# A change to a kernel

A Trainium2 kernel in raw Bass. Each change is traced through the code before it is run; then its result is given, and at the end why.

## The inputs

From the reference program:

~~~python
kernel_name = 'mk_cond_seq_d4_seqx_r4_77bd22'
~~~

The reference program's inputs, by name, type and shape:

~~~text
x: float32 [32, 256, 288]
cond_1152: float32 [32, 288]
L0_cond_w_mod: float32 [288, 1728]
L0_cond_b_mod: float32 [1728]
L0_cond_w_qkv: float32 [288, 864]
L0_cond_b_qkv: float32 [864]
L0_cond_g_q: float32 [18]
L0_cond_g_k: float32 [18]
L0_cond_w_proj: float32 [288, 288]
L0_cond_b_proj: float32 [288]
L0_cond_w1: float32 [288, 1152]
L0_cond_b1: float32 [1152]
L0_cond_w2: float32 [1152, 288]
L0_cond_b2: float32 [288]
L1_cond_qkv_w: float32 [288, 864]
L1_cond_qkv_b: float32 [864]
L1_cond_out_w: float32 [288, 288]
L1_cond_out_b: float32 [288]
L1_cond_w1: float32 [288, 1152]
L1_cond_b1: float32 [1152]
L1_cond_w2: float32 [1152, 288]
L1_cond_b2: float32 [288]
L1_cond_ada_w: float32 [288, 1728]
L1_cond_ada_b: float32 [1728]
L2_cond_w_qkv: float32 [288, 864]
L2_cond_b_qkv: float32 [864]
L2_cond_w_proj: float32 [288, 288]
L2_cond_b_proj: float32 [288]
L2_cond_qn_g: float32 [18]
L2_cond_qn_b: float32 [18]
L2_cond_kn_g: float32 [18]
L2_cond_kn_b: float32 [18]
L2_cond_w1: float32 [288, 1152]
L2_cond_b1: float32 [1152]
L2_cond_w2: float32 [1152, 288]
L2_cond_b2: float32 [288]
L2_cond_w_ada: float32 [288, 1728]
L2_cond_b_ada: float32 [1728]
L3_cond_P: float32 [288, 64]
L3_cond_W: float32 [2016, 288]
L3_cond_b: float32 [2016]
~~~

## The kernel

This version passes the check below. Parts that the changes do not touch are left out, as marked.

~~~python
from contextlib import ExitStack
import numpy as np
import concourse.bass as bass
from concourse import mybir
F32 = mybir.dt.float32
F32R = mybir.dt.float32r
I32 = mybir.dt.int32
ALU = mybir.AluOpType
ACT = mybir.ActivationFunctionType
AX = mybir.AxisListType
B, T, D = 32, 256, 288
H, HD = 16, 18
F = 4 * D
LAYERS = 3
P = 128
NT = T // P
# ... lines 17 to 31 stand in the diff
    r_e=16, r_T=2, r_x=2, r_z=1, r_zs=1, r_y=1, r_ys=1, r_o=2, r_x3=2,
)
def upto(name, run, k):
    return run * PER_RUN[name] + k
def build(nc, t):
    with ExitStack() as ctx:
        def sb(name, shape, dt=F32, at=ctx):
            return at.enter_context(nc.sbuf_tensor(name, shape, dt))
        def ps(name, shape):
            return ctx.enter_context(nc.psum_tensor(name, shape, F32))
        def sem(name):
            return ctx.enter_context(nc.semaphore(name))
        s = {name: sem(name) for name in PER_RUN}
        def wait(eng, name, run, k):
            value = upto(name, run, k)
            if not (isinstance(value, int) and value <= 0):
                eng.wait_ge(s[name], value)
        S = ps("S", [P, 4, 512])
        ABANK = [ps("A0", [P, 512]), ps("A1", [P, 512])]
        MBANK = [ps("M0", [P, 512]), ps("M1", [P, 512])]
        ident = sb("ident", [P, P])
# ... lines 53 to 60 left out
        wqkv = [sb(f"wqkv_{h}", [KP, KC, 3 * D], F32R) for h in ("hi", "lo")]
        wo = [sb(f"wo_{h}", [KP, KC, D], F32R) for h in ("hi", "lo")]
        w1 = [sb(f"w1_{h}", [KP, KC, F], F32R) for h in ("hi", "lo")]
        w2 = [sb(f"w2_{h}", [P, FM, D], F32R) for h in ("hi", "lo")]
        bqkv = sb("bqkv", [P, 3 * D])
        gam = sb("gam", [P, 2 * HD])
        bet = sb("bet", [P, 2 * HD])
# ... lines 68 to 75 left out
        amod = sb("amod", [KP, 6])
        oraw = sb("oraw", [P, 4, T])
# ... lines 78 to 90 stand in the diff
        on = flat[:, 4 * NT * D:5 * NT * D].rearrange("p (t d) -> p t d", t=NT)
# ... lines 92 to 98 stand in the diff
        veA = sb("veA", [P, NT])
        sm = sb("sm", [P, 64])
        nv = sb("nv", [P, 64])
        na = sb("na", [P, 64])
        ny = sb("ny", [P, 64])
# ... lines 104 to 134 left out
        set_done = sem("set_done")
# ... lines 136 to 149 left out
        V_RING = 2
# ... lines 151 to 154 left out
        def load_m(sp, layer, cs):
            for c in cs:
                ap, rows, cols, _ = m_chunks(layer)[c]
                if c >= V_RING:
                    sp.wait_ge(v_lo, layer * NCH + c - V_RING + 1)
                to = vst[c % V_RING][0:rows, 0:cols]
                if len(ap.shape) == 3:
                    to = to.rearrange("p (k n) -> p k n", k=ap.shape[1])
# ... lines 163 to 169 left out
        def high_m(act, layer, cs):
            for c in cs:
                _, rows, cols, to = m_chunks(layer)[c]
                act.wait_ge(v_in[c % V_RING], 16 * (layer * NCH // V_RING + c // V_RING + 1))
                act.activation(to[0], vst[c % V_RING][0:rows, 0:cols], ACT.Identity).then_inc(v_hi, 1)
        def low_m(pool, layer, cs):
            for c in cs:
                _, rows, cols, to = m_chunks(layer)[c]
# ... lines 178 to 185 left out
        def center(dve, columns, rows):
            by_head = columns.rearrange("p (h d) -> p h d", d=HD)
# ... lines 188 to 204 left out
        for layer in range(LAYERS):
# ... lines 206 to 209 left out
            rot = layer == LAYERS - 1
            eps = QK_EPS[layer]
            early = (0,) if eps is None else (0, 1)
            w = t[layer]
            def qk_run(n):
# ... lines 215 to 221 stand in the diff
                slot(None, None, first)
                slot(first, None, first + 1)
                slot(first + 1, first, first + 2)
                with eng.Fori(start, last - 1) as n:
# ... lines 226 to 235 left out
            with ExitStack() as lc:
                block = lc.enter_context(nc.Block())
                @block.sync
                def _(sp):
# ... lines 240 to 278 left out
                    for to, ap in parameter_loads:
                        sp.dma_start(to, ap).then_inc(p_in, 16)
                    load_m(sp, layer, range(V_RING))
                    slots(sp, slot)
                    sp.wait_ge(s["m_out"], upto("m_out", last, 0))
# ... lines 284 to 295 stand in the diff
                    def M_mod(n):
                        wait(pool, "m_xf", n, 0)
                        pool.tensor_copy(mmod[:, :], modT[:, layer, 6:12, bass.ds(n - first, 1)].rearrange("p c b -> p (c b)")).then_inc(s["m_mod"], 1)
                    def A_rstd(n):
# ... lines 300 to 302 left out
                        pool.tensor_scalar(veA[:, :], mvA[:, :, 1], 1.0, 1e-6, ALU.mult, ALU.add).then_inc(s["a_ve"], 1)
# ... lines 304 to 378 left out
                def _(act):
# ... lines 380 to 390 left out
                    def M_gelu(n, f):
                        wait(act, "m_h", n, f + 1)
                        if f == 0:
                            wait(act, "m_xl", n, 1)
                        if f >= 2:
                            wait(act, "m_hl", n, f - 1)
                        for i in range(min(2, FM - 2 * f)):
                            op = act.activation(hf[:, f % 2, i * T:(i + 1) * T], MBANK[f % 2][:, i * T:(i + 1) * T],
                                                ACT.Gelu if rot else ACT.Gelu_apprx_tanh, bias=b1T[:, 2 * f + i:2 * f + i + 1])
                        op.then_inc(s["m_hf"], 1)
# ... lines 401 to 442 stand in the diff
                        wait(act, "a_nT", n, 2)
                        act.activation(oh[:, 2, :], ABANK[1][0:KP, 0:T], ACT.Identity).then_inc(s["a_oh"], 1)
                    def R_x(n):
                        b = n - first
                        wait(act, "r_T", b, 1)
                        act.activation(xf2[:, 0:2, :].rearrange("p m c -> p (m c)"), MBANK[1][0:KP, :], ACT.Identity).then_inc(s["r_x"], 1)
                        wait(act, "r_T", b, 2)
                        act.activation(xf2[:, 2, :], MBANK[0][0:KP, 0:T], ACT.Identity).then_inc(s["r_x"], 1)
                    def R_z(n):
                        wait(act, "r_z", n - first, 1)
                        act.activation(zT[:, :], MBANK[1][0:ROT, 0:T], ACT.Identity).then_inc(s["r_zs"], 1)
                    def R_y(n):
                        wait(act, "r_y", n - first, 1)
                        act.activation(yT[:, :], MBANK[0][0:ROT, 0:T], ACT.Identity).then_inc(s["r_ys"], 1)
                    def slot(a, m, p):
# ... lines 458 to 464 left out
                            M_xf(m)
# ... lines 466 to 497 stand in the diff
                        elif rot and m is not None:
                            R_x(m)
                            R_z(m)
                            R_y(m)
                        if a is not None and m is None:
                            high_m(act, layer, (NCH - 1,))
                        if a is not None:
                            load_table(a, 1, ACT.Gelu if rot else ACT.Gelu_apprx_tanh)
                            A_ohi(a)
                    slots(act, slot)
# ... lines 508 to 514 stand in the diff
                    def own(op):
                        op.then_inc(dve_step, 1)
                        state["k"] += 1
                        dve.wait_ge(dve_step, state["from"] + state["k"])
# ... lines 519 to 555 left out
                    def A_xf(n, c):
# ... lines 557 to 561 left out
                        dve.tensor_scalar(xf[:, c, :], MBANK[1][0:KP, (c % 2) * T:(c % 2 + 1) * T], amod[:, 3 + c:4 + c],
                                          amod[:, c:c + 1], ALU.mult, ALU.add).then_inc(s["a_xf"], 1)
                    def A_xl(n):
                        wait(dve, "a_qkv", n, 0)
                        wait(dve, "a_xh", n, 1)
                        dve.tensor_tensor(xl[:, :, :], xf, xh[:, :, :].bitcast(F32), ALU.subtract).then_inc(s["a_xl"], 1)
                    def M_xl(n):
                        wait(dve, "m_h", n, 0)
                        wait(dve, "m_xh", n, 3)
                        dve.tensor_tensor(xl2[:, :, :], xf2, xh2[:, :, :].bitcast(F32), ALU.subtract).then_inc(s["m_xl"], 1)
# ... lines 572 to 583 stand in the diff
                    def A_heads_sum(n):
                        wait(dve, "a_sq", qk_run(n), 1)
                        own(dve.tensor_reduce(nv[:, :], sq.rearrange("p (g d) -> p g d", d=HD), AX.X, ALU.add))
                    def A_heads_rstd(n):
                        own(dve.tensor_scalar(nv[:, :], nv[:, :], 1.0 / HD, eps, ALU.mult, ALU.add))
                        own(dve.tensor_scalar(ny[:, :].bitcast(I32), nv[:, :].bitcast(I32), 1, None, ALU.logical_shift_right))
                        own(dve.tensor_scalar(ny[:, :].bitcast(I32), ny[:, :].bitcast(I32), -1.0, float(NEWTON_MAGIC), ALU.mult, ALU.add))
                        for _ in range(3):
                            own(dve.scalar_tensor_tensor(out=na[:, :], in0=ny[:, :], scalar=-0.5, in1=ny[:, :], op0=ALU.mult, op1=ALU.mult))
# ... lines 593 to 633 stand in the diff
                        dve.tensor_tensor(hl[:, 2 * f:2 * f + m, :].rearrange("p m c -> p (m c)"), hf[:, f % 2, 0:m * T],
                                          hh[:, 2 * f:2 * f + m, :].rearrange("p m c -> p (m c)").bitcast(F32),
                                          ALU.subtract).then_inc(s["m_hl"], 1)
                    def A_max(n, p):
                        wait(dve, "a_S", n, p + 1)
                        if p == 0:
                            wait(dve, "a_nm", n, 0)
                        r = 2 * (p % 2)
# ... lines 642 to 656 stand in the diff
                        wait(dve, "a_pv", n, 2 * i + 2)
                        dve.tensor_copy(oraw[:, 2 * i:2 * i + 2, :].rearrange("p m c -> p (m c)"), ABANK[i][:, :]).then_inc(s["a_o"], 1)
                    def A_out(n):
                        for i in range(NT):
                            wait(dve, "a_oT", n, i + 1)
# ... lines 662 to 672 left out
                        dve.tensor_tensor(ol[:, 2, :], ABANK[1][0:KP, 0:T], oh[:, 2, :].bitcast(F32), ALU.subtract).then_inc(s["a_ol"], 1)
# ... lines 674 to 699 left out
                    def slot(a, m, p):
# ... lines 701 to 710 left out
                        if m is not None:
# ... lines 712 to 718 stand in the diff
                                dve.wait_ge(v_lo, NCH * (layer + 1))
                            M_norm(m)
                        if a is not None:
                            A_qkv(a, (3, 4))
                            if eps is not None:
                                A_heads_sum(a)
# ... lines 725 to 732 stand in the diff
                            wait(dve, "a_pr", last, 0)
                            low_a(dve, layer + 1)
                        if m is not None:
# ... lines 736 to 764 stand in the diff
                            low_a(dve, layer)
                        if m is not None and rot:
# ... lines 767 to 796 left out
                def _(pe):
# ... lines 798 to 810 left out
                    def A_turn(n, m, part):
                        if part == 0:
                            wait(pe, "a_xn", n, 2)
                            if m is not None:
                                wait(pe, "m_x2", m, 1)
                        else:
                            wait(pe, "a_xf", n, 2)
                        for c in ((0, 1), (2,))[part]:
                            for i in range(NT):
                                op = pe.transpose(MBANK[1][0:KP, (c % 2) * T + i * P:(c % 2) * T + (i + 1) * P],
                                                  xn[:, i, c * KP:(c + 1) * KP], ident[:, :])
                        op.then_inc(s["a_xT"], 1)
                    def A_qkv(n, fills):
                        if fills[0] == 0:
                            wait(pe, "a_xl", n, 1)
                        for f in fills:
                            i, part = (f // 2, f % 2) if f < 4 else (f - 4, 2)
                            if f == 0:
                                wait(pe, "a_ex", n, -1)
                            elif f == 2:
                                wait(pe, "a_ex", n, 0)
                            elif f >= 4:
                                wait(pe, "a_qkvd", n, f - 3)
# ... lines 834 to 908 stand in the diff
                            if i == 0:
                                wait(pe, "a_o", n, 2)
                            for j in range(4):
                                op = pe.transpose(ABANK[i][:, j * P:(j + 1) * P], oraw[:, j, i * P:(i + 1) * P], ident[:, :])
                            op.then_inc(s["a_oT"], 1)
                    def A_turn_n(n):
                        wait(pe, "a_on", n, 2)
# ... lines 916 to 974 left out
                    def R_turn(n, p=None):
                        wait(pe, "m_x2", n, 2)
                        if p is not None:
                            wait(pe, "a_xf", p, 3)
                        turn3(xo, MBANK[::-1], "r_T", n)
                    def R_z(n):
                        wait(pe, "r_x", n - first, 2)
                        for k in range(KC):
                            op = pe.matmul(MBANK[1][0:ROT, 0:T], U[:, k, :], xf2[:, k, :], start=(k == 0), stop=(k == KC - 1))
                        op.then_inc(s["r_z"], 1)
                    def R_y(n):
                        wait(pe, "r_zs", n - first, 1)
                        wait(pe, "r_e", n - first, 16)
                        constant_wait(pe)
                        pe.matmul(MBANK[0][0:ROT, 0:T], eb[:, :], zT[:, :], start=True, stop=True).then_inc(s["r_y"], 1)
# ... lines 990 to 993 left out
                    def slot(a, m, p):
                        def down(i, lo, hi):
                            if m is not None and hi > lo:
                                M_down(m, i, lo, hi)
# ... lines 998 to 1024 left out
                        if eps is not None:
                            here = 18 if rot else 12
                            down(0, 0, here)
                            fills = [lambda f=f: down(0, here + (27 - here) * f // 5, here + (27 - here) * (f + 1) // 5) for f in range(5)]
                            if rot:
                                down(1, 0, 9)
                        elif m is not None:
                            fills = [lambda f=f: M_up(m, f) for f in range(2, 5)] + [lambda: down(0, 0, 12), lambda: down(0, 12, 27)]
# ... lines 1033 to 1092 stand in the diff
    HB = B // 2
    with ExitStack() as ctx:
        def sb(name, shape, dt=F32):
            return ctx.enter_context(nc.sbuf_tensor(name, shape, dt))
# ... lines 1097 to 1102 left out
        WJ = 16
# ... lines 1104 to 1115 left out
        after = sb("after", [P, ROT])
# ... lines 1117 to 1183 left out
        def _(pool):
            made = [0]
            def own(op):
                op.then_inc(const, 1)
                made[0] += 1
                pool.wait_ge(const, made[0])
            def keep(tile, rows, op, value, step=1, tilestep=-1):
                view = tile[rows[0]:rows[1], :]
                own(pool.affine_select(out=view, in_=view, compare_op=op, fill=value, base=0,
                                       pattern=[[tilestep, view.shape[1]]], channel_multiplier=step))
# ... lines 1194 to 1245 left out
        def _(dve):
# ... lines 1247 to 1249 left out
            def basis_step(j):
                count = [0]
                def own(op):
                    op.then_inc(g_step, 1)
                    count[0] += 1
                    dve.wait_ge(g_step, j * GS + count[0])
# ... lines 1256 to 1293 left out
            for c in range(NJ):
# ... lines 1295 to 1297 left out
                for h in range(2):
                    to = Bm[h * ROT:(h + 1) * ROT, :, c * WJ:(c + 1) * WJ]
# ... lines 1300 to 1442 left out
    at = np.zeros((ROT, ROT), np.int64)
    at[iu, ju] = at[ju, iu] = np.arange(iu.size)
# ... lines 1445 to 1451 left out
~~~

## The check

Each version is built for the chip and then run in the instruction-level simulator with its race detector on. The run must end, and the outputs must be finite and agree with the reference within bounds. A version can fail by a data race, a semaphore race, a deadlock, NaN or inf, wrong values, a read of memory that it has not written, or a refusal by the build. The simulator fills memory that was never written with NaN and refuses most reads of bytes that still belong to an earlier tile.

## Change 1, to the kernel above

~~~diff
--- before.py
+++ after.py
@@ -17,15 +17,16 @@
 KC, KP = 3, 96
 FM = F // P
 PAIRS = H // 2
-SLOT = 64
+SLOT = 32
+QUADS = H // 4
 ROT = 64
 SQUARINGS, TAYLOR = 9, 6
 NEWTON_MAGIC = 0x5F3759DF
 QK_EPS = (1e-6, None, 1e-5)
 PER_RUN = dict(
     a_x=16, a_g=16, a_st=1, a_ve=1, a_rs=1, a_xn=2, a_xT=2, a_xf=3, a_xh=1, a_xl=1, a_qkv=6, a_qkvd=6,
-    a_sq=1, a_nrm=1, a_qs=1, a_qh=1, a_kh=2, a_kl=1, a_T=8, a_qT=4, a_kT=4, a_S=16, a_mx=8,
-    a_nm=1, a_T2=4, a_q2a=2, a_q2d=2, a_ex=8, a_pv=4, a_o=2, a_oT=2, a_on=2, a_nT=2, a_oh=2, a_ol=2,
+    a_sq=1, a_nrm=1, a_T=4, a_qhi=2, a_khi=2, a_qlo=2, a_klo=2, a_S=12, a_mx=8,
+    a_nm=1, a_nmT=1, a_nmc=1, a_ex=8, a_pv=4, a_o=2, a_oT=2, a_on=2, a_nT=2, a_oh=2, a_ol=2,
     a_pr=2, a_prd=2, a_gb=1, a_xa=1, a_x1=2, a_warm=2,
     m_g=16, m_bn=2, m_st=1, m_ve=1, m_rs=1, m_xn=2, m_gb=1, m_xb=1, m_xT=2, m_xf=3, m_xh=3, m_xl=1, m_h=5,
     m_hf=5, m_hh=5, m_hl=5, m_y=2, m_x2=2, m_out=16, m_mod=1, a_mod=1,
@@ -78,13 +79,17 @@
         xf = oraw[0:KP, 0:3, :]
         xh = sb("xh", [KP, KC, T], F32R)
         xl = sb("xl", [KP, KC, T], F32R)
-        qs = sb("qs", [P, NT, H, SLOT], F32R)
-        ks = sb("ks", [P, NT, H, SLOT], F32R)
+        qs = sb("qs", [P, NT, H, SLOT])
+        ks = sb("ks", [P, NT, H, SLOT])
         V = sb("V", [P, NT, H, 32])
-        qT = sb("qT", [P, PAIRS, T], F32R)
-        oh, ol = (qT[0:KP, KC * i:KC * i + KC, :] for i in range(2))
-        kT = sb("kT", [P, PAIRS, T], F32R)
-        pT = sb("pT", [P, 4, 2, 512])
+        qT = sb("qT", [P, 2, QUADS, T], F32R)
+        kT = sb("kT", [P, 2, QUADS, T], F32R)
+        oh, ol = (qT[0:KP, i, 0:KC, :] for i in range(2))
+        nm4 = sb("nm4", [P, NT, 4, SLOT])
+        nmT = sb("nmT", [P, T], F32R)
+        pickf = sb("pickf", [P, QUADS, P])
+        pick = sb("pick", [P, QUADS, P], F32R)
+        pT = sb("pT", [P, 2, 4, 512])
         flat = pT[:, :, :, :].rearrange("p s a c -> p (s a c)")
         qk = flat[:, 0:NT * 2 * D].rearrange("p (t c) -> p t c", t=NT)
         sq = flat[:, NT * 2 * D:2 * NT * 2 * D]
@@ -92,7 +97,6 @@
         arrive = ([flat[0:KP, 3 * D * k:3 * D * (k + 1)] for k in range(KC)]
                   + [flat[0:KP, 9 * D:10 * D], xa[0:KP, 0, :], xa[0:KP, 1, :]])
         mx = sb("mx", [P, PAIRS, 2, NT])
-        nmx = sb("nmx", [P, PAIRS, 2, NT])
         stA = sb("stA", [P, NT, 6])
         mvA = sb("mvA", [P, NT, 2])
         rsA = sb("rsA", [P, NT])
@@ -215,7 +219,7 @@
                 return n - B if layer == 2 else n
             def wait_normed(eng, n):
                 if eps is None:
-                    wait(eng, "a_qkvd", n, 6)
+                    wait(eng, "a_qkvd", n, 4)
                 else:
                     wait(eng, "a_nrm", qk_run(n), 1)
             def slots(eng, slot):
@@ -284,12 +288,19 @@
                 @block.gpsimd
                 def _(pool):
                     def constants():
-                        pool.memset(qs[:, :, :, :].bitcast(F32), 0.0).then_inc(set_done, 1)
-                        pool.memset(ks[:, :, :, :].bitcast(F32), 0.0).then_inc(set_done, 1)
+                        pool.memset(qs[:, :, :, :], 0.0).then_inc(set_done, 1)
+                        pool.memset(ks[:, :, :, :], 0.0).then_inc(set_done, 1)
                         pool.memset(V[:, :, :, :], 0.0).then_inc(set_done, 1)
-                        pool.wait_ge(set_done, 3)
-                        pool.memset(ks[:, :, :, 0:2].bitcast(F32), 1.0).then_inc(set_done, 1)
+                        pool.memset(nm4[:, :, :, :], 0.0).then_inc(set_done, 1)
+                        pool.memset(pickf[:, :, :], 0.0).then_inc(set_done, 1)
+                        pool.wait_ge(set_done, 5)
                         pool.memset(V[:, :, :, 0:1], 1.0).then_inc(set_done, 1)
+                        for r in range(4):
+                            pool.wait_ge(set_done, 6 + r)
+                            pool.affine_select(out=pickf[:, :, :], in_=pickf[:, :, :], compare_op=ALU.not_equal, fill=1.0, base=-(SLOT + 1) * r,
+                                               pattern=[[-4, QUADS], [0, P]], channel_multiplier=1).then_inc(set_done, 1)
+                        pool.wait_ge(set_done, 10)
+                        pool.tensor_scalar(pick[:, :, :], pickf[:, :, :], 1.0, 0.0, ALU.mult, ALU.add).then_inc(set_done, 1)
                     def A_mod(n, layer, first):
                         wait(pool, "a_xf", n, 0)
                         pool.tensor_copy(amod[:, :], modT[:, layer, 0:6, bass.ds(n - first, 1)].rearrange("p c b -> p (c b)")).then_inc(s["a_mod"], 1)
@@ -401,42 +412,25 @@
                     def A_square(n):
                         wait(act, "a_qkvd", n, 4)
                         act.activation(sq, qk.rearrange("p t c -> p (t c)"), ACT.Square).then_inc(s["a_sq"], 1)
-                    def A_hi(n):
-                        wait(act, "a_T", n, 0)
-                        wait_normed(act, n)
-                        for i in range(NT):
-                            kv = qk[:, i, D:2 * D].rearrange("p (h d) -> p h d", h=H)
-                            op = act.activation(ks[:, i, :, 2:2 + HD], kv, ACT.Identity)
-                        op.then_inc(s["a_kh"], 1)
-                        wait(act, "a_T2", n, 0)
-                        for i in range(NT):
-                            qv = qk[:, i, 0:D].rearrange("p (h d) -> p h d", h=H)
-                            op = act.activation(qs[:, i, :, 2 + HD:2 + 2 * HD], qv, ACT.Identity)
-                        op.then_inc(s["a_qh"], 1)
-                        for i in range(NT):
-                            kv = qk[:, i, D:2 * D].rearrange("p (h d) -> p h d", h=H)
-                            op = act.activation(ks[:, i, :, 2 + 2 * HD:2 + 3 * HD], kv, ACT.Identity)
-                        op.then_inc(s["a_kh"], 1)
-                    def A_turned(n, f):
+                    def A_hi(n, f):
                         if f == 0:
                             wait(act, "a_S", n, 0)
                             wait(act, "a_pr", n, 0)
                         wait(act, "a_T", n, 2 * f + 1)
-                        act.activation(qT[:, 2 * f:2 * f + 2, :].rearrange("p m c -> p (m c)"), ABANK[0][:, :], ACT.Identity).then_inc(s["a_qT"], 1)
+                        act.activation(qT[:, 0, 2 * f:2 * f + 2, :].rearrange("p m c -> p (m c)"), ABANK[0][:, :], ACT.Identity).then_inc(s["a_qhi"], 1)
                         wait(act, "a_T", n, 2 * f + 2)
-                        act.activation(kT[:, 2 * f:2 * f + 2, :].rearrange("p m c -> p (m c)"), ABANK[1][:, :], ACT.Identity).then_inc(s["a_kT"], 1)
-                    def A_turned2(n, f):
-                        wait(act, "a_T2", n, f + 1)
-                        act.activation(qT[:, 2 * f:2 * f + 2, :].rearrange("p m c -> p (m c)"), ABANK[f % 2][:, :], ACT.Identity).then_inc(s["a_q2a"], 1)
+                        act.activation(kT[:, 0, 2 * f:2 * f + 2, :].rearrange("p m c -> p (m c)"), ABANK[1][:, :], ACT.Identity).then_inc(s["a_khi"], 1)
+                    def A_shift(n):
+                        wait(act, "a_nmT", n, 1)
+                        act.activation(nmT[:, :], ABANK[0][:, 0:T], ACT.Identity).then_inc(s["a_nmc"], 1)
                     def load_table(n, i, function):
                         wait(act, "a_warm", n, i)
                         act.activation(warm[:, i:i + 1], mhalf[:, 0:1], function).then_inc(s["a_warm"], 1)
-                    def A_exp(n, p):
-                        if p >= 4:
-                            wait(act, "a_pv", n, p // 2 - 1)
-                        wait(act, "a_S", n, PAIRS + p + 1)
-                        r = 2 * (p % 2)
-                        act.activation(pT[:, p % 4, :, :], S[:, r:r + 2, :], ACT.Exp, scale=float(HD) ** -0.5).then_inc(s["a_ex"], 1)
+                    def A_exp(n, g, h):
+                        if g >= 2:
+                            wait(act, "a_pv", n, g - 1)
+                        wait(act, "a_S", n, PAIRS + g + 1)
+                        act.activation(pT[:, g % 2, 2 * h:2 * h + 2, :], S[:, 2 * h:2 * h + 2, :], ACT.Exp, scale=float(HD) ** -0.5).then_inc(s["a_ex"], 1)
                     def A_ohi(n):
                         wait(act, "a_nT", n, 1)
                         act.activation(oh[:, 0:2, :].rearrange("p m c -> p (m c)"), ABANK[0][0:KP, :], ACT.Identity).then_inc(s["a_oh"], 1)
@@ -466,32 +460,26 @@
                         if a is None and m is not None and layer < LAYERS - 1:
                             wait(act, "a_pr", last, 0)
                             high_a(act, layer + 1)
-                        if a is not None and eps is None:
-                            A_hi(a)
                         late = a is not None and eps is None
                         if m is not None:
-                            for f in range(2 if late else 5 if rot else 4):
+                            for f in range(2 if late else 5):
                                 M_gelu(m, f)
-                        if a is not None and eps is not None:
-                            A_hi(a)
-                        if m is not None and not late and not rot:
-                            M_gelu(m, 4)
                         if a is not None:
-                            for f in range(4):
-                                if m is not None and late and f in (1, 3):
-                                    M_gelu(m, 2 + f // 2)
-                                A_turned(a, f)
+                            A_hi(a, 0)
                             if m is not None and late:
+                                M_gelu(m, 2)
+                            A_hi(a, 1)
+                            if m is not None and late:
+                                M_gelu(m, 3)
                                 M_gelu(m, 4)
                             load_table(a, 0, ACT.Exp)
-                            A_turned2(a, 0)
-                            A_turned2(a, 2)
-                            for i in range(PAIRS):
-                                A_exp(a, i)
+                            A_shift(a)
+                            for i in range(2 * QUADS):
+                                A_exp(a, i // 2, i % 2)
                                 if m is not None and rot:
-                                    if i == 4:
+                                    if i == 3:
                                         R_x(m)
-                                    if i == 6:
+                                    if i == 5:
                                         R_z(m)
                                     if i == 7:
                                         R_y(m)
@@ -508,7 +496,7 @@
                 @block.vector
                 def _(dve):
                     STEPS_P = 1
-                    STEPS_A = 4 + (14 if eps is not None else 0) + (1 if rot else 0)
+                    STEPS_A = 1 + (14 if eps is not None else 0) + (1 if rot else 0)
                     STEPS_M = 2
                     base = steps[0]
                     state = {}
@@ -572,12 +560,16 @@
                     def A_qkv(n, fills):
                         if fills[0] == 0:
                             wait(dve, "a_pv", n, 0)
+                            if eps is None:
+                                wait(dve, "a_T", n, 0)
                         for f in fills:
                             wait(dve, "a_qkv", n, f + 1)
                             i, part = (f // 2, f % 2) if f < 4 else (f - 4, 2)
-                            to = qk[:, i, part * D:(part + 1) * D] if part < 2 else V[:, i, :, 1:1 + HD]
                             a, b = S[:, f % 4, 0:D], bqkv[:, part * D:(part + 1) * D]
-                            if part == 2:
+                            if part < 2 and eps is not None:
+                                to = qk[:, i, part * D:(part + 1) * D]
+                            else:
+                                to = (qs[:, i, :, 0:HD], ks[:, i, :, 0:HD], V[:, i, :, 1:1 + HD])[part]
                                 a, b = (z.rearrange("p (h d) -> p h d", h=H) for z in (a, b))
                             dve.tensor_tensor(to, a, b, ALU.add).then_inc(s["a_qkvd"], 1)
                     heads = qk.rearrange("p t c -> p (t c)").rearrange("p (g d) -> p g d", d=HD)
@@ -593,41 +585,36 @@
                             own(dve.tensor_tensor(na[:, :], na[:, :], nv[:, :], ALU.mult))
                             own(dve.scalar_tensor_tensor(out=ny[:, :], in0=na[:, :], scalar=1.5, in1=ny[:, :], op0=ALU.add, op1=ALU.mult))
                     def A_heads_norm(n, m):
-                        own(dve.tensor_tensor(heads, heads, ny[:, :].unsqueeze(2).broadcast_to([P, 64, HD]), ALU.mult))
+                        wait(dve, "a_T", n, 0)
+                        by_head = qk.rearrange("p t (x h d) -> p t x h d", x=2, d=HD)
+                        scale = ny[:, :].rearrange("p (t x h) -> p t x h", t=NT, x=2)
+                        for x in range(2):
+                            for j in range(NT):
+                                to = ks[:, j, :, 0:HD] if x and not rot else by_head[:, j, x]
+                                op = dve.tensor_tensor(to, by_head[:, j, x], scale[:, j, x].unsqueeze(2).broadcast_to([P, H, HD]), ALU.mult)
+                        own(op)
                         if m is not None:
                             M_hl(m, 1)
-                        for table, op in ((gam, ALU.mult),) + (((bet, ALU.add),) if rot else ()):
-                            parts = 2 if rot else 1
+                        if rot:
                             for j in range(NT):
-                                part = qk[:, j, 0:parts * D].rearrange("p (x h d) -> p x h d", h=H, d=HD)
-                                step = dve.tensor_tensor(part, part, table[:, 0:parts * HD].rearrange("p (x d) -> p x d", d=HD)
-                                                         .unsqueeze(2).broadcast_to([P, parts, H, HD]), op)
-                            if table is (bet if rot else gam):
-                                step.then_inc(s["a_nrm"], 1)
-                                wait(dve, "a_nrm", qk_run(n), 1)
-                            else:
-                                own(step)
-                                if m is not None:
-                                    M_hl(m, 2)
-                    def A_halves(n):
-                        wait(dve, "a_T2", n, 0)
-                        wait(dve, "a_qkvd", n, 6)
-                        dve.memset(qs[:, :, :, 0:2].bitcast(F32), 0.0)
-                        for i in range(NT):
-                            qv = qk[:, i, 0:D].rearrange("p (h d) -> p h d", h=H)
-                            op = dve.tensor_copy(qs[:, i, :, 2:2 + HD], qv)
-                        own(op)
-                        for i in range(NT):
-                            qv = qk[:, i, 0:D].rearrange("p (h d) -> p h d", h=H)
-                            op = dve.tensor_tensor(qs[:, i, :, 2 + 2 * HD:2 + 3 * HD], qv, qs[:, i, :, 2:2 + HD].bitcast(F32), ALU.subtract)
-                        op.then_inc(s["a_qs"], 1)
-                        wait(dve, "a_kh", n, 1)
-                        wait(dve, "a_T", n, 0)
-                        for i in range(NT):
-                            op = dve.tensor_tensor(
-                                ks[:, i, :, 2 + HD:2 + 2 * HD], qk[:, i, D:2 * D].rearrange("p (h d) -> p h d", h=H),
-                                ks[:, i, :, 2:2 + HD].bitcast(F32), ALU.subtract)
-                        op.then_inc(s["a_kl"], 1)
+                                part = qk[:, j, 0:2 * D].rearrange("p (x h d) -> p x h d", h=H, d=HD)
+                                step = dve.tensor_tensor(part, part, gam[:, :].rearrange("p (x d) -> p x d", d=HD)
+                                                         .unsqueeze(2).broadcast_to([P, 2, H, HD]), ALU.mult)
+                            own(step)
+                            if m is not None:
+                                M_hl(m, 2)
+                        for x, slots_of in ((0, qs), (1, ks))[0:2 if rot else 1]:
+                            for j in range(NT):
+                                step = dve.tensor_tensor(slots_of[:, j, :, 0:HD], by_head[:, j, x],
+                                                         (bet if rot else gam)[:, x * HD:(x + 1) * HD].unsqueeze(1).broadcast_to([P, H, HD]),
+                                                         ALU.add if rot else ALU.mult)
+                        step.then_inc(s["a_nrm"], 1)
+                    def A_lo(n, f):
+                        for x, (bank, done, hi) in enumerate(((ABANK[0], "a_qlo", "a_qhi"), (ABANK[1], "a_klo", "a_khi"))):
+                            wait(dve, hi, n, f + 1)
+                            t = (qT, kT)[x]
+                            dve.tensor_tensor(t[:, 1, 2 * f:2 * f + 2, :].rearrange("p m c -> p (m c)"), bank[:, :],
+                                              t[:, 0, 2 * f:2 * f + 2, :].rearrange("p m c -> p (m c)").bitcast(F32), ALU.subtract).then_inc(s[done], 1)
                     def M_hl(n, f):
                         wait(dve, "m_hh", n, f + 1)
                         m = min(2, FM - 2 * f)
@@ -642,15 +629,10 @@
                         dve.tensor_reduce(mx[:, p, :, :], S[:, r:r + 2, :].rearrange("p a (t k) -> p a t k", t=NT),
                                           AX.X, ALU.max).then_inc(s["a_mx"], 1)
                     def A_negmax(n):
-                        wait(dve, "a_T", n, 8)
+                        wait(dve, "a_nmT", n, 0)
                         wait(dve, "a_mx", n, PAIRS)
-                        own(dve.tensor_scalar(nmx[:, :, :, :], mx[:, :, :, :], -1.0, None, ALU.mult))
-                        view = nmx[:, :, :, :].rearrange("p q a t -> p t (q a)")
-                        own(dve.tensor_copy(qs[:, :, :, 0], view))
-                        dve.tensor_tensor(qs[:, :, :, 1], view, qs[:, :, :, 0].bitcast(F32), ALU.subtract).then_inc(s["a_nm"], 1)
-                    def A_turned2(n, f):
-                        wait(dve, "a_T2", n, f + 1)
-                        dve.tensor_copy(qT[:, 2 * f:2 * f + 2, :].rearrange("p m c -> p (m c)"), ABANK[f % 2][:, :]).then_inc(s["a_q2d"], 1)
+                        dve.tensor_scalar(nm4[:, :, :, 0:H], mx[:, :, :, :].rearrange("p q a t -> p t (q a)").unsqueeze(2).broadcast_to([P, NT, 4, H]),
+                                          -1.0, None, ALU.mult).then_inc(s["a_nm"], 1)
                     def A_oraw(n, p, i):
                         if i == 0 and p is not None:
                             wait(dve, "a_xl", p, 1)
@@ -712,7 +694,7 @@
                             M_stats(m)
                         if a is not None:
                             if m is None and layer == 0:
-                                dve.wait_ge(set_done, 5)
+                                dve.wait_ge(set_done, 11)
                             A_qkv(a, (1, 2) if eps is None else (2,))
                         if m is not None:
                             if isinstance(m, int) and m == first:
@@ -725,8 +707,6 @@
                             A_qkv(a, (5,))
                         if m is not None:
                             M_xl(m)
-                        if a is not None and eps is None:
-                            A_halves(a)
                         if a is not None and eps is not None:
                             A_heads_rstd(a)
                         if a is None and m is not None and layer < LAYERS - 1:
@@ -736,29 +716,29 @@
                             M_hl(m, 0)
                         if a is not None and eps is not None:
                             A_heads_norm(a, m)
-                        if a is not None and eps is not None:
-                            A_halves(a)
+                        if a is not None and eps is None:
+                            A_lo(a, 0)
                         if m is not None:
                             for f in range(1 if a is None or eps is None else 3 if rot else 2,
                                            5 if a is None or eps is not None else 2):
                                 M_hl(m, f)
                         if a is not None:
+                            if eps is not None:
+                                A_lo(a, 0)
                             for i in range(PAIRS):
                                 A_max(a, i)
-                                if m is not None and eps is None and i in (0, 2, 4):
+                                if i == 1:
+                                    A_lo(a, 1)
+                                if m is not None and eps is None and i in (1, 3, 5):
                                     M_hl(m, 2 + i // 2)
                             A_negmax(a)
                         if m is not None:
                             M_x2(m, 0)
-                        if a is not None:
-                            A_turned2(a, 1)
                         if p is not None and (a is not None or layer == 0):
                             A_stats(p)
                         if a is None and m is not None and layer < LAYERS - 1:
                             A_stats(last)
                             A_norm(last)
-                        if a is not None:
-                            A_turned2(a, 3)
                         if p is not None and (a is not None or layer == 0):
                             A_norm(p)
                         if a is None and m is None and layer == 0:
@@ -834,75 +814,69 @@
                             three(S[:, f % 4, 0:D], (xh, xl), wqkv, KC,
                                   lambda x, k: x[:, k, i * P:(i + 1) * P],
                                   lambda wt, k: wt[:, k, part * D:(part + 1) * D]).then_inc(s["a_qkv"], 1)
-                    def A_turn_pairs(bank, x, f):
-                        for p in range(2):
+                    def A_turn_quads(bank, x, f):
+                        for q in range(2):
                             for i in range(NT):
-                                op = pe.transpose(bank[:, p * T + i * P:p * T + (i + 1) * P],
-                                                  x[:, i, 4 * f + 2 * p:4 * f + 2 * p + 2, :].rearrange("p h d -> p (h d)").bitcast(F32), ident[:, :])
+                                op = pe.transpose(bank[:, q * T + i * P:q * T + (i + 1) * P],
+                                                  x[:, i, 8 * f + 4 * q:8 * f + 4 * q + 4, :].rearrange("p h d -> p (h d)"), ident[:, :])
                         return op
                     def A_turn_q(n, f):
                         if f == 0:
                             wait(pe, "a_prd", n, 0)
-                            wait(pe, "a_qh", n, 1)
-                            wait(pe, "a_qs", n, 1)
+                            wait_normed(pe, n)
                         else:
-                            wait(pe, "a_qT", n, f)
-                        A_turn_pairs(ABANK[0], qs, f).then_inc(s["a_T"], 1)
+                            wait(pe, "a_qhi", n, f)
+                            wait(pe, "a_qlo", n, f)
+                        A_turn_quads(ABANK[0], qs, f).then_inc(s["a_T"], 1)
                     def A_turn_k(n, f):
-                        if f == 0:
-                            wait(pe, "a_kh", n, 2)
-                            wait(pe, "a_kl", n, 1)
-                        else:
-                            wait(pe, "a_kT", n, f)
-                        A_turn_pairs(ABANK[1], ks, f).then_inc(s["a_T"], 1)
+                        if f:
+                            wait(pe, "a_khi", n, f)
+                            wait(pe, "a_klo", n, f)
+                        A_turn_quads(ABANK[1], ks, f).then_inc(s["a_T"], 1)
                     def A_scores(n, p):
-                        if p % 2 == 0:
-                            wait(pe, "a_qT", n, p // 2 + 1)
-                            wait(pe, "a_kT", n, p // 2 + 1)
+                        if p % 4 == 0:
+                            wait(pe, "a_qhi", n, p // 4 + 1)
+                            wait(pe, "a_khi", n, p // 4 + 1)
                         if p < 2:
                             wait(pe, "a_qkvd", n, 6)
                         else:
                             wait(pe, "a_mx", n, p - 1)
                         for i in range(NT):
                             for a in range(2):
-                                rows = slice(a * SLOT, (a + 1) * SLOT)
-                                op = pe.matmul(S[:, 2 * (p % 2) + a, i * T:(i + 1) * T], qT[rows, p, i * P:(i + 1) * P], kT[rows, p, :],
+                                r = 2 * (p % 2) + a
+                                rows = slice(SLOT * r, SLOT * (r + 1))
+                                op = pe.matmul(S[:, r, i * T:(i + 1) * T], qT[rows, 0, p // 2, i * P:(i + 1) * P], kT[rows, 0, p // 2, :],
                                                start=True, stop=True)
                         op.then_inc(s["a_S"], 1)
-                    def A_turn_q2(n, f):
-                        if f == 0:
-                            wait(pe, "a_qT", n, 4)
-                            wait(pe, "a_nm", n, 1)
-                        if f == 1:
-                            wait(pe, "a_kT", n, 4)
-                        if f == 2:
-                            wait(pe, "a_q2a", n, 1)
-                        if f == 3:
-                            wait(pe, "a_q2d", n, 1)
-                        A_turn_pairs(ABANK[f % 2], qs, f).then_inc(s["a_T2"], 1)
-                    def A_scoresT(n, p):
-                        if p % 2 == 0:
-                            wait(pe, "a_q2a" if p % 4 == 0 else "a_q2d", n, p // 4 + 1)
-                        if p < 2:
-                            wait(pe, "a_mx", n, PAIRS - 1 + p)
+                    def A_turn_max(n):
+                        wait(pe, "a_qlo", n, 2)
+                        wait(pe, "a_nm", n, 1)
+                        for t in range(NT):
+                            op = pe.transpose(ABANK[0][:, t * P:(t + 1) * P], nm4[:, t, :, :].rearrange("p r h -> p (r h)"), ident[:, :])
+                        op.then_inc(s["a_nmT"], 1)
+                    def A_scoresT(n, g):
+                        if g == 0:
+                            wait(pe, "a_nmc", n, 1)
+                            wait(pe, "a_klo", n, 2)
+                            wait(pe, "a_mx", n, PAIRS)
                         else:
-                            wait(pe, "a_ex", n, p - 1)
+                            wait(pe, "a_ex", n, 2 * g)
                         for i in range(NT):
-                            for a in range(2):
-                                rows = slice(a * SLOT, (a + 1) * SLOT)
-                                op = pe.matmul(S[:, 2 * (p % 2) + a, i * T:(i + 1) * T], kT[rows, p, i * P:(i + 1) * P], qT[rows, p, :],
-                                               start=True, stop=True)
+                            at = slice(i * P, (i + 1) * P)
+                            for j in range(4):
+                                for a in range(4):
+                                    rows = slice(SLOT * a, SLOT * (a + 1))
+                                    keys = (kT[rows, 0, g, at], kT[rows, 0, g, at], kT[rows, 1, g, at], pick[rows, g, :])[j]
+                                    queries = (qT[rows, 0, g, :], qT[rows, 1, g, :], qT[rows, 0, g, :], nmT[rows, :])[j]
+                                    op = pe.matmul(S[:, a, i * T:(i + 1) * T], keys, queries, start=(j == 0), stop=(j == 3))
                         op.then_inc(s["a_S"], 1)
-                    def A_pv(n, j):
-                        if j == 0:
-                            wait(pe, "a_q2a", n, 2)
-                            wait(pe, "a_q2d", n, 2)
-                        wait(pe, "a_ex", n, 2 * j + 2)
+                    def A_pv(n, g):
+                        wait(pe, "a_ex", n, 2 * g + 2)
                         for i in range(NT):
-                            for g in range(4):
-                                op = pe.matmul(ABANK[j // 2][32 * g:32 * g + 32, (j % 2) * T:(j % 2 + 1) * T], V[:, i, 4 * j + g, :],
-                                               pT[:, (2 * j + g // 2) % 4, g % 2, i * T:(i + 1) * T], start=(i == 0), stop=(i == NT - 1),
-                                               tile_position=(0, 32 * g))
+                            for a in range(4):
+                                op = pe.matmul(ABANK[g // 2][32 * a:32 * a + 32, (g % 2) * T:(g % 2 + 1) * T], V[:, i, 4 * g + a, :],
+                                               pT[:, g % 2, a, i * T:(i + 1) * T], start=(i == 0), stop=(i == NT - 1),
+                                               tile_position=(0, 32 * a))
                         op.then_inc(s["a_pv"], 1)
                     def A_turn_o(n):
                         for i in range(NT):
@@ -1033,60 +1007,54 @@
                         else:
                             fills = [lambda: None] * 5
                         if m is None and layer == 0:
-                            pe.wait_ge(set_done, 5)
+                            pe.wait_ge(set_done, 11)
                         A_turn_q(a, 0)
                         A_turn_k(a, 0)
-                        if eps is None:
-                            fills[0]()
+                        fills[0]()
+                        A_scores(a, 0)
+                        A_scores(a, 1)
                         A_turn_q(a, 1)
-                        if eps is not None:
-                            fills[0]()
                         A_turn_k(a, 1)
-                        for f in range(4):
+                        fills[1]()
+                        for f in range(1, 4):
                             A_scores(a, 2 * f)
                             A_scores(a, 2 * f + 1)
-                            if f < 2:
-                                A_turn_q(a, f + 2)
-                                A_turn_k(a, f + 2)
                             fills[f + 1]()
-                        places = ((9, 12, 16, 16, 21, 24, 27), (0, 3, 7, 7, 12, 15, 27), (17, 20, 24, 27, 27, 27, 27))[layer]
+                        places = ((4, 7, 12, 16, 19, 21, 24, 27), (3, 6, 11, 15, 18, 20, 24, 27), (14, 18, 23, 27, 27, 27, 27, 27))[layer]
                         down(1, 9 if rot else 0, places[0])
-                        A_turn_q2(a, 0)
-                        A_turn_q2(a, 1)
+                        A_turn_max(a)
                         down(1, places[0], places[1])
-                        A_turn_q2(a, 2)
-                        A_turn_q2(a, 3)
                         A_scoresT(a, 0)
+                        down(1, places[1], places[2])
                         A_scoresT(a, 1)
-                        down(1, places[1], places[2])
-                        for j in range(1, 4):
-                            A_scoresT(a, 2 * j)
-                            A_scoresT(a, 2 * j + 1)
-                            A_pv(a, j - 1)
-                            if j == 1:
-                                down(1, places[2], places[3])
-                                if p is not None:
-                                    A_turn(p, m, 0)
-                            if p is not None and j == 2:
-                                A_turn(p, m, 1)
-                            if m is not None and rot:
-                                if j == 2:
-                                    R_turn(m, p)
-                                if j == 3:
-                                    R_z(m)
-                                    R_y(m)
+                        A_pv(a, 0)
+                        if p is not None:
+                            A_turn(p, m, 0)
+                        down(1, places[2], places[3])
+                        A_scoresT(a, 2)
+                        A_pv(a, 1)
+                        if p is not None:
+                            A_turn(p, m, 1)
+                        if m is not None and rot:
+                            R_turn(m, p)
+                        down(1, places[3], places[4])
+                        A_scoresT(a, 3)
+                        A_pv(a, 2)
+                        if m is not None and rot:
+                            R_z(m)
+                            R_y(m)
+                        down(1, places[4], places[5])
                         A_pv(a, 3)
-                        down(1, places[3], places[4])
                         if rot and m is not None:
                             R_out(m)
                         A_turn_o(a)
                         if p is not None:
                             A_qkv(p, (0,))
-                        down(1, places[4], places[5])
+                        down(1, places[5], places[6])
                         A_turn_n(a)
                         if p is not None and eps is not None:
                             A_qkv(p, (1,))
-                        down(1, places[5], places[6])
+                        down(1, places[6], places[7])
                         A_proj(a)
                     slots(pe, slot)
 def preamble(nc, t, sem, S, ABANK, MBANK, ident, modT, U, UT, mhalf, gates, expm):
~~~

### Trace

1. Hunks in order.
 - Constants: `SLOT` 64→32, `QUADS`=4; `PER_RUN` has a_T=4, a_S=12, new a_qhi/khi/qlo/klo=2 and a_nmT/nmc=1.
 - Buffers: `qs`/`ks` become F32 at half size; `qT`/`kT` become [P,2,4,T]; `oh`/`ol` are re-aliased; `nm4`, `nmT`, `pickf`, `pick` are new; `pT` is reshaped; `nmx` goes.
 - `wait_normed`: 6→4 for `eps is None`.
 - Pool constants: new memsets, four `affine_select`, a `pick` copy; `set_done` reaches 11.
 - ScalarE: `A_hi(n, f)`, `A_shift`, `A_exp(n, g, h)`, slot order.
 - VectorE: `STEPS_A`, `A_qkv`, `A_heads_norm`, `A_lo`, `A_negmax`, slot order.
 - TensorE: quad transposes, scores on 32-row tiles, `A_turn_max`, four-product `A_scoresT`, `A_pv`, slot order.

2. Space. `qs` and `ks` shrink from 8192 to 4096 bytes each per partition. `nm4` and `nmT` add 1024 each, `pickf` and `pick` 2048 each, and `nmx` frees 128. `qT`, `kT`, `pT` keep their size. The sum falls by about 2 KiB, so space cannot refuse it.

3. Constants. Five memsets bring `set_done` to 5, V's ones column to 6. The loop waits 6, 7, 8, 9 and increments to 10; `pool.wait_ge(set_done, 10)` precedes the `pick` write, giving 11. VectorE and TensorE wait 11 in layer 0's `slot(first, None, first + 1)`. The select fills 1.0 where partition − 33r − 4q = 0: for r=3, q=3 that is partition 111, in rows 96–127 at offset 15 = head 4·3+3. Every (r, q) lies in row group r. Each in-place select waits for the one before. The counts agree.

4. Do the maxima reach those rows? `A_scores` writes bank `r = 2*(p%2)+a` from rows 32r of quad `p//2`, so the head is 2p+a. `mx` is viewed as `p t (q a)`, head order. `nm4[:, t, r, h]` turns to partition 32r+h. Columns 16–31 are zero from the memset. `pick[rows, g, :]` selects row 4g+a and adds −max per query to every key. Rounding of `nmT` to F32R is one shift for all keys of a query, and V's ones column carries the same factor. The three other products are hi·hi, hi·lo, lo·hi. The arithmetic is right.

5. Padding. `qs` and `ks` are written only in 0:18, so 18:32 stay zero through all layers. The hi and lo parts there are zero too. No unwritten byte is read.

6. Own counts on VectorE. Old: `A_halves` 1, `A_negmax` 2, one elsewhere, which makes 4. Both removed sources total 3, leaving 1. With eps: sum 1, rstd 3+9=12, norm 1, which makes 14; rot adds gam's one. `STEPS_A` matches.

7. WAR on `qs`/`ks`. With `eps is None`, `A_qkv` waits `a_T` (n,0) at fill 0 before any write; otherwise `A_heads_norm` waits it first. In-place normalisation is followed by `own(op)` before qk is read again. TensorE's `wait_normed` needs `a_qkvd` 4, and fills 0–3 are exactly q and k of both halves. `A_turn_k(a, 0)` has no wait but follows `A_turn_q` on one queue, and the a_nrm increment comes after the `ks` writes. Closed.

8. ABANK. First turn: `a_prd` (n,0). Second turn: `a_qhi`/`a_qlo` and `a_khi`/`a_klo` at 1. `A_lo` waits the hi count before it reads, so ScalarE and VectorE never read one bank together, which the Trainium skill's PSUM page calls a collision. `A_turn_max` waits `a_qlo` 2; `A_pv(0)` into ABANK[0] follows `a_nmc` 1 and `A_pv(2)` into ABANK[1] follows `a_klo` 2, both waited in `A_scoresT(0)`. Ordered.

9. S banks. Scores p waits `a_mx` p−1; `A_scoresT(0)` waits all 8; g waits `a_ex` 2g. Next run's fill 0 waits `a_ex` 8n−1: the seventh exp is (3,0), banks 0 and 1; fill 2 waits the eighth. Row tile a always writes bank a, so concurrent row tiles keep separate banks as the PSUM page demands. The group of i=0 in a bank ends at j=3 before i=1 starts it again, so the cleared bits hurt nothing.

10. `pT` and aliases. Old flat offset for head 4j+g was 1024·((2j+g//2)%4)+512·(g%2); new is 2048·(g%2)+512·a. They are identical, so aliases `qk`, `on`, `arrive` meet the same bytes. `A_exp` with g≥2 waits `a_pv` g−1, which is group g−2 done. `oh` and `ol` take the hi and lo halves of `qT`; `A_hi` at f=0 waits `a_S` and `a_pr` of earlier runs, and `nmT` is rewritten only after that.

11. Deadlock, middle layer (`eps is None`). ScalarE: gelu 0, 1, `A_hi(0)`, gelu 2, `A_hi(1)`, gelu 3, 4. TensorE: turns 0, up 2, scores 0 and 1, turns 1, up 3, scores 2 and 3, up 4. VectorE: `M_hl(0)`, `A_lo(0)`, `M_hl(1)`, max 0, max 1, `A_lo(1)`, `M_hl(2)`. Turns 1 need `A_lo(0)`, which needs `A_hi(0)`; gelu 2 needs m_h 3 and m_hl 1, both earlier; `A_lo(1)` needs `A_hi(1)`, after gelu 2. Gelu 4 needs m_hl 3, which is `M_hl(2)`, and up 4, which needs max 0 and 1. `M_hl` 3 and 4 sit at i=3 and 5, before the last down. No cycle. In the other layers gelu 4 needs `M_hl(2)`, which VectorE issues before `A_lo(0)`.

12. Last layer's rotation. `R_x` sits after exp 3. `R_turn` follows `A_pv(1)`, which needs `a_ex` 4: met. down(1) reaches 27 at places[3], before `R_turn`'s `m_x2` 2. `R_z` on ScalarE follows exp 5, and TensorE's `R_z` follows `A_pv(2)`, needing `a_ex` 6: met. `R_y` after exp 7 follows. The lines placing `M_x2(m, 1)` are left out; the relative order of turns and downs stays near the old one.

13. Operand legality. `qT[rows, ...]`, `kT`, `pick`, `nmT` at rows 96–127 are new, without `tile_position`. `A_pv` passes one explicitly, for columns. The skill's tensor engine page admits start partitions 0/32/64/96, with the row position taken from the operands. Whether the builder infers 96 is not shown. `pick`, `nmT`, `qT`, `kT` are all written through F32R views. `A_lo` has one PSUM input; Pool touches only SBUF.

14. Weighing. No ordering, count or arithmetic fault appears. The riskiest access is the row tile at partition 96 without a stated position; the skill's rule for start partitions admits it, and a refusal by the build is the main alternative. The riskiest shared bytes are ABANK[0] under `A_turn_max`, closed by `wait(pe, "a_qlo", n, 2)`. The forecast is a pass.

Verdict before the run: it passes the check (chance of passing: 68 in 100).

### Result

The version passed the check. It also gave the right result on a Trainium2 chip.

## Why change 1 passed

A near version failed with a data race:

~~~text
RaceCondition: Serialization hazard (Pool instruction with Q7 core 2 writing SBUF partitions 32-47 then Pool instruction with Q7 core 0 writing SBUF partitions 32-47): the earlier instruction is Pool instruction #167 and engine Pool is only synchronized with Pool instructions through #166 when the current instruction issues; two Q7 cores both reading, or both writing, the same 16 SBUF partitions at the same time can corrupt data and hang the Pool engine (seen on trn2 hardware). Make the Pool engine wait for the earlier instruction's completion before it issues the current one.
Earlier instruction:
[cut]
~~~

From that version to this one:

~~~diff
--- before.py
+++ after.py
@@ -297,6 +297,6 @@
                         pool.memset(V[:, :, :, 0:1], 1.0).then_inc(set_done, 1)
                         for r in range(4):
-                            view = pickf[SLOT * r:SLOT * (r + 1), :, :]
-                            pool.affine_select(out=view, in_=view, compare_op=ALU.not_equal, fill=1.0, base=-r,
+                            pool.wait_ge(set_done, 6 + r)
+                            pool.affine_select(out=pickf[:, :, :], in_=pickf[:, :, :], compare_op=ALU.not_equal, fill=1.0, base=-(SLOT + 1) * r,
                                                pattern=[[-4, QUADS], [0, P]], channel_multiplier=1).then_inc(set_done, 1)
                         pool.wait_ge(set_done, 10)
@@ -717,5 +717,5 @@
                         if a is not None and eps is not None:
                             A_heads_norm(a, m)
-                        if a is not None:
+                        if a is not None and eps is None:
                             A_lo(a, 0)
                         if m is not None:
@@ -724,4 +724,6 @@
                                 M_hl(m, f)
                         if a is not None:
+                            if eps is not None:
+                                A_lo(a, 0)
                             for i in range(PAIRS):
                                 A_max(a, i)
@@ -1019,5 +1021,5 @@
                             A_scores(a, 2 * f + 1)
                             fills[f + 1]()
-                        places = ((4, 7, 12, 16, 19, 21, 24, 27), (3, 6, 11, 15, 18, 20, 24, 27), (13, 16, 21, 25, 27, 27, 27, 27))[layer]
+                        places = ((4, 7, 12, 16, 19, 21, 24, 27), (3, 6, 11, 15, 18, 20, 24, 27), (14, 18, 23, 27, 27, 27, 27, 27))[layer]
                         down(1, 9 if rot else 0, places[0])
                         A_turn_max(a)
~~~

The place most easily broken is the building of `pickf` on Pool. The near version gave each `affine_select` a 32-partition view, `pickf[SLOT * r:SLOT * (r + 1), :, :]`, with no wait between them or after the memset of V's ones column. In a Pool compute instruction the Q7 cores are counted from the operand's start partition. So for the view starting at 32, core 0 serves partitions 32-47, while in an instruction starting at 0 core 2 serves them. The message names exactly that: core 2, then core 0, writing partitions 32-47, with Pool synchronized only through #166 while the earlier instruction is #167. The earlier one is likely the memset of V's ones column, `pool.memset(V[:, :, :, 0:1], 1.0)`, which `pool.wait_ge(set_done, 5)` does not cover; the cut text would name it.

The passing version starts every select at partition 0, so the core map never shifts, and adds `pool.wait_ge(set_done, 6 + r)`, so each select also waits for the instruction before it. `base=-(SLOT + 1) * r` keeps the fill at partition 33r+4q, inside the same row group. The rule comes from the message and the settled core map; the wait as remedy is in both the message and the GPSIMD skill page.

The trace in hindsight. The forecast was right. Step 3 decided it: it counted 5, 6, then waits 6 to 9, 10 and 11, and noted "Each in-place select waits for the one before", which is the line the near version lacked. It saw the wait as ordering of `pickf` and did not mention the cores' partition map, so the reason is only partly reached.

Step 11 says "In the other layers gelu 4 needs `M_hl(2)`, which VectorE issues before `A_lo(0)`". The code waits `m_hl` at f−1 = 3, the third `M_hl`, index 2, which in those layers does precede `A_lo(0)`; so that holds.

Step 12 rested on left-out lines for `M_x2(m, 1)`, and step 13 left open whether the builder infers row 96; the pass settles both.

To carry over. When Pool compute instructions follow one another on operands that start at different partitions, check that a wait for the earlier one's completion stands between them, because the Q7 cores are counted from each operand's start partition.
